# A change to a kernel

A Trainium2 kernel in Tile. Each change is traced through the code before it is run; then its result is given, and at the end why.

## The inputs

From the reference program:

~~~python
kernel_name = 'mk_conv_preact_d2_conv_nchw192_5630f3'
~~~

The reference program's inputs, by name, type and shape:

~~~text
x: float32 [4, 192, 128, 128]
L0_conv_conv1_w: float32 [48, 192]
L0_conv_mag_s_w: float32 [16, 16, 3, 3]
L0_conv_mag_s_b: float32 [16]
L0_conv_mag_f_w: float32 [16, 16]
L0_conv_mag_f_b: float32 [16]
L0_conv_mag_w: float32 [16, 16]
L0_conv_mag_b: float32 [16]
L0_conv_pha_w: float32 [16, 16]
L0_conv_pha_b: float32 [16]
L0_conv_conv_0_w: float32 [16, 16]
L0_conv_conv_0_b: float32 [16]
L0_conv_conv_1_w: float32 [16, 16]
L0_conv_conv_1_b: float32 [16]
L0_conv_conv2_w: float32 [192, 48]
L1_conv_ln_g: float32 [192]
L1_conv_ln_b: float32 [192]
L1_conv_in_proj_w: float32 [768, 192]
L1_conv_conv_w: float32 [384, 1, 4]
L1_conv_conv_b: float32 [384]
L1_conv_x_proj_w: float32 [44, 384]
L1_conv_dt_proj_w: float32 [384, 12]
L1_conv_dt_proj_b: float32 [384]
L1_conv_A_log: float32 [384, 16]
L1_conv_Dp: float32 [384]
L1_conv_out_proj_w: float32 [192, 384]
~~~

## The kernel

This version passes the check below. Parts that the changes do not touch are left out, as marked.

~~~python
import math
from contextlib import ExitStack
import numpy as np
import concourse.bass as bass
import concourse.tile as tile
from concourse import mybir
from concourse.masks import make_identity
F32 = mybir.dt.float32
I32 = mybir.dt.int32
AF = mybir.ActivationFunctionType
ALU = mybir.AluOpType
PSUM = bass.MemoryType.PSUM
DRAM = bass.MemoryType.DRAM
S = 128
C = 192
CH = 96
GROUP = 6
NC = 16
L = S // 2 + 1
LO, HI = 19, 109
WIN = HI - LO
DI = 384
NJ = DI // 128
NS = 16
RANK = 12
T = 512
ROWS = 8
PIECE = ROWS * S
NPIECE = S // ROWS
TWO_PI_HI = 6.28125
TWO_PI_MID = 0.0019350051879882812
TWO_PI_LO = 2.0 * math.pi - TWO_PI_HI - TWO_PI_MID
ROUND = 12582912.0
PI_F32 = 3.1415925
def _bc(ap, axis, n):
    a = ap.unsqueeze(axis)
    shape = list(a.shape)
    shape[axis] = n
    return a.to_broadcast(shape)
def _group_stats(nc, small, psum, g_ones, mv, out, eps):
    ps = psum.tile([CH, 512], F32, name="ps")
    nc.tensor.matmul(ps[:, 0:2], g_ones, mv[:, :, 0], start=True, stop=True)
    nc.vector.tensor_scalar(out[:, :, 0], ps[:, 0:2], 1.0 / GROUP, None, ALU.mult)
    d = small.tile([CH, 2], F32, name="gs_d")
# ... lines 45 to 47 left out
    ps2 = psum.tile([CH, 512], F32, name="ps")
    nc.tensor.matmul(ps2[:, 0:2], g_ones, d, start=True, stop=True)
    v = small.tile([CH, 2], F32, name="gs_v")
# ... lines 51 to 53 left out
def _polar(nc, pool, re, im, n):
    def tmp():
        return pool.tile([128, NC * L], F32, name="u")[:, 0:n]
# ... lines 57 to 81 left out
def _from_polar(nc, pool, half_pi, mag, pha, n):
    def tmp():
        return pool.tile([128, NC * L], F32, name="u")[:, 0:n]
# ... lines 85 to 91 left out
    nc.scalar.activation(co, co, AF.Sin, bias=half_pi, scale=-1.0)
# ... lines 93 to 96 left out
def layer0(tc, x, xmid, st2, w):
    nc = tc.nc
    B = x.shape[0]
    with ExitStack() as ctx:
        def pool(name, bufs, **kw):
            return ctx.enter_context(tc.tile_pool(name=name, bufs=bufs, **kw))
        cp = pool("l0c", 1)
        dram = pool("l0d", 2, space=DRAM)
# ... lines 105 to 113 left out
        def const(name):
            src = w[name]
            t = cp.tile(list(src.shape), F32, name="c_" + name)
            nc.sync.dma_start(out=t, in_=src)
            return t
# ... lines 119 to 122 left out
        half_pi = cp.tile([128, 1], F32, name="half_pi")
        nc.vector.memset(half_pi, math.pi / 2)
        magC = cp.tile([128, 18, WIN + 2], F32, name="magC")
        nc.vector.memset(magC, 0.0)
        dmag = []
        zrow = cp.tile([1, S], F32, name="zrow")
        nc.vector.memset(zrow, 0.0)
        for i in range(min(2, B)):
            d = dram.tile([NC * S + 2, S], F32, name=f"dmag{i}", bufs=1)
# ... lines 132 to 134 left out
        def split(v):
            return v.rearrange("(t p) f -> p t f", p=CH)
        def load(b, p):
            xt = xp.tile([CH, 2, PIECE], F32, name="xt")
            src = x[b].rearrange("c h w -> c (h w)")[:, p * PIECE : (p + 1) * PIECE]
            nc.sync.dma_start(out=xt, in_=split(src))
            return xt
        def bn(st, p, xt):
            for t in range(2):
                for q in range(PIECE // 512):
                    nc.vector.bn_stats(
                        st[:, t, p * (PIECE // 512) + q, :], xt[:, t, q * 512 : (q + 1) * 512]
                    )
        def bn_done(st, out):
            mv = sp.tile([CH, 2, 2], F32, name="mv")
            for t in range(2):
                nc.vector.bn_aggr(mv[:, t, :], st[:, t, :, :])
            _group_stats(nc, sp, psA, g_ones, mv, out, 1e-5)
        def normalized(xt, gst):
            xn = xnp.tile([CH, 2, PIECE], F32, name="xn")
            for t in range(2):
                nc.vector.tensor_scalar(
                    xn[:, t, :], xt[:, t, :], gst[:, t, 0:1], gst[:, t, 1:2],
                    ALU.subtract, ALU.mult,
                )
            return xn
        def analyse(xT, c0, cat, lhs, nl, g):
            z = zp.tile([128, 2, 4, S], F32, name="z")[:, :, :, 0:nl]
            for q in range(2):
                ps = psA.tile([128, 512], F32, name="ps")
# ... lines 165 to 172 left out
            for first, second in ((0, 2), (1, 0)):
                ps = psA.tile([128, 512], F32, name="ps")
# ... lines 175 to 179 left out
        def spectrum(xT, c0, cat, lhs, nl, groups):
            n = 4 * nl * len(groups)
            re = up.tile([128, NC * L], F32, name="u")[:, 0:n]
            im = up.tile([128, NC * L], F32, name="u")[:, 0:n]
            for i, g in enumerate(groups):
                pr, pi = analyse(xT, c0, cat, lhs, nl, g)
                at = slice(4 * nl * i, 4 * nl * (i + 1))
                nc.scalar.copy(re[:, at], pr)
                nc.vector.tensor_scalar(im[:, at], pi, 0.0, None, ALU.add)
                yield
            return _polar(nc, up, re, im, n)
        def by_row(d, c0, nch):
            return d[c0 * S : (c0 + nch) * S, :].rearrange("(c k) l -> k c l", k=S)
        def linear(i, rhs, n):
            ps = psA.tile([128, 512], F32, name="ps")
            nc.tensor.matmul(ps[:, 0:n], bd[:, i, :], rhs, start=True, stop=True)
            return ps[:, 0:n]
        def analysis(b, got):
            st = sp.tile([CH, 2, NPIECE * (PIECE // 512), 6], F32, name="st")
# ... lines 199 to 201 left out
            gst = sp.tile([CH, 2, 2], F32, name="gst")
            bn_done(st, gst)
            xT = imp.tile([128, 2 * NC, S], F32, name="img")
            for p in range(NPIECE):
                xn = normalized(load(b, p), gst)
                ps = psA.tile([128, 512], F32, name="ps")
# ... lines 208 to 219 left out
        def branches(b, got):
            xT = got["xT"]
            dm = dmag[b % len(dmag)]
            dp = dram.tile([NC * S, S], F32, name="dp")
# ... lines 224 to 231 left out
            dh = [dram.tile([NC * S, L], F32, name=f"dh{i}") for i in range(2)]
# ... lines 233 to 237 left out
            magQ = qp.tile([128, 18, S], F32, name="magQ")
# ... lines 239 to 254 left out
            df = [dram.tile([NC * S, S], F32, name=f"df{i}") for i in range(2)]
            dpv = dp.rearrange("(p r) l -> p (r l)", r=16)
            for half in range(2):
                n = 8 * S
                mo = up.tile([128, NC * L], F32, name="u")[:, 0:n]
                po = up.tile([128, NC * L], F32, name="u")[:, 0:n]
                ph = up.tile([128, NC * L], F32, name="u")[:, 0:n]
                nc.sync.dma_start(out=ph, in_=dpv[:, half * n : (half + 1) * n])
                for q in range(2):
# ... lines 264 to 266 left out
                    pss = psA.tile([128, 512], F32, name="ps")
# ... lines 268 to 274 left out
                    f = zp.tile([128, 4, S], F32, name="f")
                    s = zp.tile([128, 4, WIN], F32, name="s")
# ... lines 277 to 282 left out
                    nc.vector.scalar_tensor_tensor(
                        s, v, bdb[:, 0:1], _bc(rm[:, 0, rows], 2, WIN), ALU.add, ALU.mult
                    )
                    nc.vector.tensor_add(fc, fc, s)
                    nc.scalar.activation(
                        mo[:, at], linear(10, f, 512), AF.Identity, bias=bdb[:, 2:3]
                    )
                    nc.scalar.activation(
                        po[:, at], linear(11, ph[:, at], 512), AF.Identity, bias=bdb[:, 3:4]
                    )
                    yield
                for src, dst in zip(_from_polar(nc, up, half_pi, mo, po, n), df):
                    nc.sync.dma_start(
                        out=dst.rearrange("(p r) l -> p (r l)", r=16)[:, half * n : (half + 1) * n],
                        in_=src,
                    )
            n = NC * L
            di = [dram.tile([NC * S, L], F32, name=f"di{i}") for i in range(2)]
            inner = []
            for src in dh:
                t = up.tile([128, NC * L], F32, name="u")
                nc.sync.dma_start(out=t, in_=src.rearrange("(p r) l -> p (r l)", r=16))
                for q in range(4):
                    at = slice(4 * L * q, 4 * L * (q + 1))
                    nc.scalar.activation(
                        t[:, at], linear(12, t[:, at], 4 * L), AF.Identity, bias=bdb[:, 4:5]
                    )
                inner.append(t)
                yield
            for src, dst in zip(_from_polar(nc, up, half_pi, *inner, n), di):
                nc.sync.dma_start(out=dst.rearrange("(p r) l -> p (r l)", r=16), in_=src)
            img = imp.tile([128, 2 * NC, S], F32, name="img")
            for half in range(2):
                fq = [up.tile([128, NC * L], F32, name="u")[:, 0 : 8 * S] for _ in range(2)]
                fq = [t.rearrange("k (c l) -> k c l", c=8) for t in fq]
                for t, src in zip(fq, df):
                    nc.sync.dma_start(out=t, in_=by_row(src, 8 * half, 8))
                for q in range(4):
                    z = zp.tile([128, 2, 2, S], F32, name="zi")
                    ps = psA.tile([128, 512], F32, name="ps")
                    v = ps.rearrange("p (c r l) -> p c r l", c=2, r=2)
                    for cc in range(2):
                        for r in range(2):
                            nc.tensor.matmul(
                                v[:, cc], fq[r][:, 2 * q + cc, :], fi_cat[:, r], start=r == 0, stop=r == 1
                            )
                    nc.scalar.copy(z, v)
                    ps = psA.tile([128, 512], F32, name="ps")
                    v = ps.rearrange("p (c r l) -> p c r l", c=2, r=2)
                    for cc in range(2):
                        for r in range(2):
                            nc.tensor.matmul(
                                v[:, cc], z[:, cc, r, :], fi_cat[:, r], start=r == 0, stop=r == 1
                            )
                    sq = zp.tile([128, 2, 2, S], F32, name="sq")
                    nc.scalar.activation(sq, v, AF.Square)
                    c = 8 * half + 2 * q
                    nc.gpsimd.tensor_add(img[:, c : c + 2, :], sq[:, :, 0, :], sq[:, :, 1, :])
                    yield
            nc.scalar.activation(img[:, 0:NC, :], img[:, 0:NC, :], AF.Sqrt)
            hq = [up.tile([128, NC * L], F32, name="u") for _ in range(2)]
            hq = [t.rearrange("k (c l) -> k c l", c=NC) for t in hq]
            for t, src in zip(hq, di):
                nc.sync.dma_start(out=t, in_=by_row(src, 0, NC))
            for q in range(4):
                po4 = psA.tile([128, 512], F32, name="ps")
                for e in range(2):
                    z = zp.tile([128, 2, 2, S], F32, name="zi")
                    ps = psA.tile([128, 512], F32, name="ps")
                    v = ps.rearrange("p (c r l) -> p c r l", c=2, r=2)
                    for cc in range(2):
                        for r in range(2):
                            nc.tensor.matmul(
                                v[0:L, cc], hq[r][:, 4 * q + 2 * e + cc, :], ri_cat[:, r],
                                start=r == 0, stop=r == 1,
                            )
                    nc.scalar.copy(z[0:L], v[0:L])
                    for cc in range(2):
                        for r in range(2):
                            at = slice((2 * e + cc) * S, (2 * e + cc + 1) * S)
                            nc.tensor.matmul(
                                po4[:, at], z[0:L, cc, r, :], ri_out[:, r, :], start=r == 0, stop=r == 1
                            )
                nc.vector.tensor_copy(
                    img[:, NC + 4 * q : NC + 4 * q + 4, :], po4.rearrange("p (c l) -> p c l", c=4)
                )
                yield
            dimg = dram.tile([2 * NC, S, S], F32, name="dimg")
            nc.sync.dma_start(out=dimg.rearrange("c h w -> h c w"), in_=img)
            got.update(dimg=dimg)
        def synthesis(b, got):
            gst, dimg = got["gst"], got["dimg"]
            st = sp.tile([CH, 2, NPIECE * (PIECE // 512), 6], F32, name="st")
            dflat = dimg.rearrange("c h w -> c (h w)")
            for p in range(NPIECE):
                xt = load(b, p)
                xn = normalized(xt, gst)
                cat = qp.tile([3 * NC, PIECE], F32, name="cat", bufs=2)
                nc.sync.dma_start(out=cat[NC:, :], in_=dflat[:, p * PIECE : (p + 1) * PIECE])
                x0 = qp.tile([NC, PIECE], F32, name="x0", bufs=2)
                for q in range(PIECE // 512):
                    at = slice(q * 512, (q + 1) * 512)
                    ps = psA.tile([128, 512], F32, name="ps")
                    for t in range(2):
                        nc.tensor.matmul(
                            ps[0:NC], w1T[:, t, 0:NC], xn[:, t, at], start=t == 0, stop=t == 1
                        )
                    nc.scalar.copy(x0[:, at], ps[0:NC])
                    ps = psA.tile([128, 512], F32, name="ps")
                    nc.tensor.matmul(ps[0:NC], c0T, x0[:, at], start=True, stop=True)
                    nc.scalar.activation(cat[0:NC, at], ps[0:NC], AF.Identity, bias=c0b)
                    pr = psB.tile([CH, 2, 512], F32, name="pr")
                    for t in range(2):
                        nc.tensor.matmul(
                            pr[:, t, :], w2T[:, t * CH : (t + 1) * CH], cat[:, at], start=True, stop=True
                        )
                    nc.vector.tensor_add(xt[:, :, at], xt[:, :, at], pr)
                bn(st, p, xt)
                nc.gpsimd.dma_start(
                    out=split(xmid[b][:, p * PIECE : (p + 1) * PIECE]), in_=xt
                )
            bn_done(st, st2[:, b])
        got = [{} for _ in range(B)]
        for _ in analysis(0, got[0]):
            pass
        for b in range(B):
            ahead = analysis(b + 1, got[b + 1]) if b + 1 < B else iter(())
            for _ in branches(b, got[b]):
                next(ahead, None)
            for _ in ahead:
                pass
            synthesis(b, got[b])
def layer1(tc, xmid, out, st2, w, n_tok=S * S):
    nc = tc.nc
    B = len(xmid)
    NCHUNK = n_tok // T
    G = 2
    with ExitStack() as ctx:
        def pool(name, bufs, **kw):
            return ctx.enter_context(tc.tile_pool(name=name, bufs=bufs, **kw))
        cp = pool("l1c", 1)
        dram = pool("l1d", 3, space=DRAM)
        xp = pool("l1x", 3)
        lp = pool("l1l", 1)
        fp = pool("l1f", 2)
        tp = pool("l1t", 2)
        bcp = pool("l1b", 2)
        scp = pool("l1s", 4)
        op = pool("l1o", 1)
        ps1 = pool("l1p", 4, space=PSUM)
        psy = pool("l1y", 4, space=PSUM)
        def const(name):
            src = w[name]
            t = cp.tile(list(src.shape), F32, name="c_" + name)
            nc.sync.dma_start(out=t, in_=src)
            return t
        wiT, ln_g, ln_b, xpT, dtT, dtb = (const(k) for k in ("wiT", "ln_g", "ln_b", "xpT", "dtT", "dtb"))
        cw, cb, dp, woT, A = (const(k) for k in ("cw", "cb", "dp", "woT", "A_log"))
        ident = cp.tile([128, 128], F32, name="ident")
        make_identity(nc, ident)
        ones = cp.tile([128, CH], F32, name="ones")
        nc.vector.memset(ones, 1.0)
        eps = cp.tile([128, 1], F32, name="eps")
        nc.vector.memset(eps, 1e-5)
        bxz = cp.tile([128, 2 * NJ], F32, name="bxz")
        ps = ps1.tile([128, 512], F32, name="ps")
        for m in range(2 * NJ):
            for t in range(2):
                nc.tensor.matmul(
                    ps[:, m : m + 1], wiT[:, t, m * 128 : (m + 1) * 128], ln_b[:, t : t + 1],
                    start=t == 0, stop=t == 1,
                )
        nc.vector.tensor_copy(bxz, ps[:, 0 : 2 * NJ])
        for t in range(2):
            nc.vector.tensor_scalar(wiT[:, t, :], wiT[:, t, :], ln_g[:, t : t + 1], None, ALU.mult)
        nc.scalar.activation(A, A, AF.Exp)
        nc.vector.tensor_scalar(A, A, -1.0, None, ALU.mult)
        dcw = cp.tile([128, NJ, 4, 128], F32, name="dcw")
        ddp = cp.tile([128, NJ, 128], F32, name="ddp")
        for j in range(NJ):
            for k in range(4):
                nc.vector.tensor_scalar(dcw[:, j, k, :], ident, cw[:, j, k : k + 1], None, ALU.mult)
            nc.vector.tensor_scalar(ddp[:, j, :], ident, dp[:, j : j + 1], None, ALU.mult)
        last = {}
        def psum():
            return ps1.tile([128, 512], F32, name="ps")
        def front(i, got):
            b, ch = divmod(i, NCHUNK)
            at = slice(ch * T, (ch + 1) * T)
            xm = xp.tile([CH, 2, T], F32, name="xm")
            nc.sync.dma_start(out=xm, in_=xmid[b][:, at].rearrange("(t p) f -> p t f", p=CH))
            s = lp.tile([CH, 2, T], F32, name="s")
            for t in range(2):
                nc.vector.tensor_scalar(
                    s[:, t, :], xm[:, t, :], st2[:, b, t, 0:1], st2[:, b, t, 1:2],
                    ALU.subtract, ALU.mult,
                )
            mu = psum()
            for t in range(2):
                nc.tensor.matmul(mu[0:CH], ones[0:CH, :], s[:, t, :], start=t == 0, stop=t == 1)
            yield
            nc.vector.scalar_tensor_tensor(
                s, _bc(mu[0:CH], 1, 2), -1.0 / C, s, ALU.mult, ALU.add
            )
            sq = lp.tile([CH, 2, T], F32, name="sq")
            nc.scalar.activation(sq, s, AF.Square)
            yield
            var = psum()
            for q in range(4):
                for t in range(2):
                    nc.tensor.matmul(
                        var[:, q : q + 1], sq[:, t, q * 128 : (q + 1) * 128], ones[0:CH, 0:1],
                        start=t == 0, stop=t == 1,
                    )
            rs = tp.tile([128, 4], F32, name="rs")
            nc.scalar.activation(rs, var[:, 0:4], AF.Sqrt, bias=eps, scale=1.0 / C)
            nc.vector.reciprocal(rs, rs)
            dg = lp.tile([128, 4, 128], F32, name="dg")
            nc.vector.tensor_tensor(dg, _bc(ident, 1, 4), _bc(rs, 2, 128), ALU.mult)
            rb = psum()
            for q in range(4):
                nc.tensor.matmul(
                    rb[0:CH, q * 128 : (q + 1) * 128], ones, dg[:, q, :], start=True, stop=True
                )
            yield
            nc.vector.tensor_tensor(s, s, _bc(rb[0:CH], 1, 2), ALU.mult)
            xs = fp.tile([128, NJ, T + 3], F32, name="xs")
            if ch == 0:
                nc.gpsimd.memset(xs[:, :, 0:3], 0.0)
            else:
                nc.gpsimd.tensor_copy(xs[:, :, 0:3], last["xs"][:, :, T : T + 3])
            last["xs"] = xs
            zs = fp.tile([128, NJ, T], F32, name="zs")
            u = fp.tile([128, NJ, T], F32, name="u")
            def in_proj(m):
                pp = psum()
                for t in range(2):
                    nc.tensor.matmul(
                        pp, wiT[:, t, m * 128 : (m + 1) * 128], s[:, t, :], start=t == 0, stop=t == 1
                    )
                return pp
            for j in range(NJ):
                nc.scalar.activation(xs[:, j, 3:], in_proj(j), AF.Identity, bias=bxz[:, j : j + 1])
            yield
            for j in range(NJ):
                pc = psum()
                for k in range(4):
                    nc.tensor.matmul(
                        pc, dcw[:, j, k, :], xs[:, j, k : k + T], start=k == 0, stop=k == 3
                    )
                nc.scalar.activation(u[:, j, :], pc, AF.Silu, bias=cb[:, j : j + 1])
            for j in range(NJ):
                nc.scalar.activation(
                    zs[:, j, :], in_proj(NJ + j), AF.Silu, bias=bxz[:, NJ + j : NJ + j + 1]
                )
            yield
            px = psum()
            for j in range(NJ):
                nc.tensor.matmul(
                    px[0 : RANK + 2 * NS], xpT[:, j, :], u[:, j, :], start=j == 0, stop=j == NJ - 1
                )
            xd = tp.tile([RANK + 2 * NS, T], F32, name="xd")
            nc.scalar.copy(xd, px[0 : RANK + 2 * NS])
            dbc = dram.tile([2, NS, T], F32, name="dbc")
            nc.sync.dma_start(out=dbc.rearrange("a s t -> (a s) t"), in_=xd[RANK:, :])
            yield
            dt = fp.tile([128, NJ, T], F32, name="dt")
            dtu = fp.tile([128, NJ, T], F32, name="dtu")
            for j in range(NJ):
                pd = psum()
                nc.tensor.matmul(
                    pd, dtT[:, j * 128 : (j + 1) * 128], xd[0:RANK, :], start=True, stop=True
                )
                e = tp.tile([128, T], F32, name="e")
                r = tp.tile([128, T], F32, name="r")
                nc.scalar.activation(e, pd, AF.Abs, bias=dtb[:, j : j + 1])
                nc.scalar.activation(dt[:, j, :], pd, AF.Relu, bias=dtb[:, j : j + 1])
                nc.scalar.activation(e, e, AF.Exp, scale=-1.0)
                nc.vector.tensor_scalar(r, e, 1.0, -1.0, ALU.add, ALU.add)
                nc.gpsimd.tensor_sub(r, e, r)
                nc.scalar.activation(e, e, AF.Ln, bias=1.0)
                nc.gpsimd.tensor_add(r, r, e)
                nc.gpsimd.tensor_add(dt[:, j, :], dt[:, j, :], r)
                nc.gpsimd.tensor_mul(dtu[:, j, :], dt[:, j, :], u[:, j, :])
                yield
            got.update(xm=xm, zs=zs, u=u, dt=dt, dtu=dtu, dbc=dbc)
        def back(i, got):
            b, ch = divmod(i, NCHUNK)
            dt, dtu, u, zs, xm, dbc = (got[k] for k in ("dt", "dtu", "u", "zs", "xm", "dbc"))
            py = [psy.tile([128, T], F32, name="py") for _ in range(NJ)]
            carry = tp.tile([128, NJ, NS], F32, name="carry")
            before = last.get("carry")
            for sg in range(NS // G):
                bc = bcp.tile([128, 2, G, T], F32, name="bc")
                nc.sync.dma_start(
                    out=bc, in_=dbc[:, sg * G : (sg + 1) * G, :].partition_broadcast(128)
                )
                for j in range(NJ):
                    da = scp.tile([128, G, T], F32, name="da")
                    db = scp.tile([128, G, T], F32, name="db")
                    h = scp.tile([128, G, T], F32, name="h")
                    for g in range(G):
                        st = sg * G + g
                        nc.scalar.activation(
                            da[:, g, :], dt[:, j, :], AF.Exp, scale=A[:, j, st : st + 1]
                        )
                    nc.vector.tensor_tensor(db, _bc(dtu[:, j, :], 1, G), bc[:, 0], ALU.mult)
                    for g in range(G):
                        st = sg * G + g
                        nc.vector.tensor_tensor_scan(
                            h[:, g, :], da[:, g, :], db[:, g, :],
                            0.0 if ch == 0 else before[:, j, st : st + 1], ALU.mult, ALU.add,
                        )
                    nc.gpsimd.tensor_copy(carry[:, j, sg * G : (sg + 1) * G], h[:, :, T - 1])
                    eng = nc.gpsimd if (sg * NJ + j) % 4 == 3 else nc.vector
                    eng.tensor_tensor(db, h, bc[:, 1], ALU.mult)
                    for g in range(G):
                        nc.tensor.matmul(
                            py[j], ident, db[:, g, :], start=sg == 0 and g == 0, stop=False
                        )
                    yield
            last["carry"] = carry
            yg = op.tile([128, NJ, T], F32, name="yg")
            for j in range(NJ):
                nc.tensor.matmul(py[j], ddp[:, j, :], u[:, j, :], start=False, stop=True)
                nc.vector.tensor_mul(yg[:, j, :], py[j], zs[:, j, :])
            o = op.tile([CH, 2, T], F32, name="o", bufs=2)
            for t in range(2):
                po = psum()
                for j in range(NJ):
                    nc.tensor.matmul(
                        po[0:CH], woT[:, j, t * CH : (t + 1) * CH], yg[:, j, :],
                        start=j == 0, stop=j == NJ - 1,
                    )
                nc.vector.tensor_add(o[:, t, :], po[0:CH], xm[:, t, :])
            nc.gpsimd.dma_start(
                out=out[b][:, ch * T : (ch + 1) * T].rearrange("(t p) f -> p t f", p=CH), in_=o
            )
        total = B * NCHUNK
        got = [{} for _ in range(total)]
        for _ in front(0, got[0]):
            pass
        for i in range(total):
            ahead = front(i + 1, got[i + 1]) if i + 1 < total else iter(())
            for n, _ in enumerate(back(i, got[i])):
                if n % 2 == 0:
                    next(ahead, None)
            for _ in ahead:
                pass
            got[i] = None
def _transforms():
    n = S
    def conv(a, k):
        m = a.shape[-1] + k.shape[0] - 1
        return np.fft.ifft(np.fft.fft(a, n=m, axis=-1) * np.fft.fft(k, n=m))
    def fractional(f):
        a = 0.5
        alpha = a * math.pi / 2
        y = np.zeros((len(f), 2 * n - 1), complex)
        y[:, ::2] = f
        fi = conv(y, np.sinc(np.arange(-(2 * n - 3), 2 * n - 2) / 2.0))[:, 2 * n - 3 : 4 * n - 4]
        fi = np.pad(fi, ((0, 0), (n - 1, n - 1)))
        k = np.arange(-2 * n + 2, 2 * n - 1)
        chirp = np.exp(-1j * math.pi / n * math.tan(alpha / 2) / 4 * k**2)
        c = math.pi / n / math.sin(alpha) / 4
        m = np.arange(-(4 * n - 4), 4 * n - 3)
        r = conv(chirp * fi, np.exp(1j * c * m**2))[:, 4 * n - 4 : 8 * n - 7]
        r = chirp * r * math.sqrt(c / math.pi)
        return np.exp(-1j * (1 - a) * math.pi / 4) * r[:, n - 1 : 3 * n - 2 : 2]
    eye = np.eye(n)
    order = (np.arange(n) + n // 2) % n
    back = np.argsort(order)
    centred = (np.fft.ifft(eye[:, order], axis=-1) * math.sqrt(n))[:, back]
    fT = fractional(eye)
    gT = fractional(centred)
    k = np.outer(np.arange(n), np.arange(n)) % n
    co, si = np.cos(2 * np.pi * np.arange(n) / n), np.sin(2 * np.pi * np.arange(n) / n)
    co[[n // 4, 3 * n // 4]] = 0.0
    si[[0, n // 2]] = 0.0
    co, si = co[k], si[k]
    twice = np.full((L, 1), 2.0)
    twice[[0, L - 1]] = 1.0
    def both(re, im):
        return np.stack([np.concatenate([re, im], 1), np.concatenate([-im, re], 1)], 1)
    got = {
        "fr_cat": np.concatenate([fT.real, fT.imag], 1),
        "fr_lhs": np.stack([fT.real, fT.imag, -fT.imag], 1),
        "fi_cat": both(gT.real, gT.imag),
        "rf_cat": np.concatenate([co[:, :L], -si[:, :L]], 1),
        "rf_lhs": np.stack([co, -si, si], 1),
        "ri_cat": both(co / n, si / n),
        "ri_out": np.stack([twice * co[:L] / n, -twice * si[:L] / n], 1),
    }
    rows = np.arange(8)[:, None] * 16 - 1 + np.arange(18)[None]
    inside = ((rows >= LO) & (rows < HI)).astype(np.float32)
    got["rowmask"] = np.tile(np.stack([inside, 1 - inside], 1), (NC, 1, 1))
    c = np.arange(CH) // GROUP
    got["g_ones"] = c[:, None] == c[None]
    return {k: np.ascontiguousarray(v, np.float32) for k, v in got.items()}
def _laid_out(i):
    f = {k.removeprefix("L0_conv_").removeprefix("L1_conv_"): np.asarray(v) for k, v in i.items()}
    def by_half(a):
        return np.swapaxes(a.reshape(2, CH, *a.shape[1:]), 0, 1)
    def by_tile(a):
        return np.swapaxes(a.reshape(NJ, 128, *a.shape[1:]), 0, 1)
    taps = [f["mag_s_w"][:, :, r, c] for r in range(3) for c in range(3)]
    mats = taps + [f["mag_f_w"], f["mag_w"], f["pha_w"], f["conv_1_w"]]
    bd = np.zeros((NC, 8, len(mats), NC, 8), np.float32)
    for m, a in enumerate(mats):
        for blk in range(8):
            bd[:, blk, m, :, blk] = a.T
    biases = [f[k] for k in ("mag_s_b", "mag_f_b", "mag_b", "pha_b", "conv_1_b")]
    got = {
        "x": f["x"],
        "w1T": by_half(f["conv1_w"].T),
        "w2T": f["conv2_w"].T,
        "c0T": f["conv_0_w"].T,
        "c0b": f["conv_0_b"][:, None],
        "bd": bd.reshape(128, len(mats), 128),
        "bdb": np.stack([np.repeat(b, 8) for b in biases], 1),
        "wiT": by_half(f["in_proj_w"].T),
        "ln_g": by_half(f["ln_g"]),
        "ln_b": by_half(f["ln_b"]),
        "xpT": by_tile(f["x_proj_w"].T),
        "dtT": f["dt_proj_w"].T,
        "dtb": by_tile(f["dt_proj_b"]),
        "cw": by_tile(f["conv_w"][:, 0, :]),
        "cb": by_tile(f["conv_b"]),
        "dp": by_tile(f["Dp"]),
        "woT": by_tile(f["out_proj_w"].T),
        "A_log": by_tile(f["A_log"]),
    }
    return {k: np.ascontiguousarray(v) for k, v in got.items()}
def program(tc, x, out, w):
    B = x.shape[0]
    with (
        tc.tile_pool(name="keep", bufs=1) as keep,
        tc.tile_pool(name="mid", bufs=1, space=DRAM) as mid,
    ):
        st2 = keep.tile([CH, B, 2, 2], F32, name="st2")
        xmid = [mid.tile([C, S * S], F32, name=f"xmid{b}") for b in range(B)]
        layer0(tc, x, xmid, st2, w)
        layer1(tc, xmid, [out[b].rearrange("c h w -> c (h w)") for b in range(B)], st2, w)
def kernel(**inputs):
    import concourse.bacc as bacc
    from concourse.bass_utils import run_bass_kernel_spmd
    nc = bacc.Bacc("TRN2", target_bir_lowering=False, num_devices=1)
    arrays, aps = {}, {}
    for name, a in {**_laid_out(inputs), **_transforms()}.items():
        arrays[f"in_{name}"] = a
        aps[name] = nc.dram_tensor(f"in_{name}", a.shape, mybir.dt.from_np(a.dtype), kind="ExternalInput").ap()
    out = nc.dram_tensor("out_0", aps["x"].shape, F32, kind="ExternalOutput").ap()
    with tile.TileContext(nc) as tc:
        program(tc, aps["x"], out, aps)
    r = run_bass_kernel_spmd(nc, [arrays], core_ids=[0])
    return r.results[0]["out_0"]
~~~

## The check

Each version is built for the chip and then run in the instruction-level simulator with its race detector on. The run must end, and the outputs must be finite and agree with the reference within bounds. A version can fail by a data race, a semaphore race, a deadlock, NaN or inf, wrong values, a read of memory that it has not written, or a refusal by the build. The simulator fills memory that was never written with NaN and refuses most reads of bytes that still belong to an earlier tile. Tile gives a tile its slot at its first write; tiles of one tag take their slots in the order in which the code first writes them, while other ready work may be reordered; a deadlock over slots is found when the kernel is built.

## Change 1, to the kernel above

~~~diff
--- before.py
+++ after.py
@@ -424,13 +424,15 @@
         dram = pool("l1d", 3, space=DRAM)
         xp = pool("l1x", 3)
         lp = pool("l1l", 1)
-        fp = pool("l1f", 2)
+        jp = pool("l1j", 4)
         tp = pool("l1t", 2)
-        bcp = pool("l1b", 2)
+        bcp = pool("l1b", NS // G)
         scp = pool("l1s", 4)
         op = pool("l1o", 1)
-        ps1 = pool("l1p", 4, space=PSUM)
-        psy = pool("l1y", 4, space=PSUM)
+        ps1 = pool("l1p", 2, space=PSUM)
+        psd = pool("l1q", 1, space=PSUM)
+        psa = pool("l1a", 3, space=PSUM)
+        psy = pool("l1y", 2, space=PSUM)
         def const(name):
             src = w[name]
             t = cp.tile(list(src.shape), F32, name="c_" + name)
@@ -444,6 +446,10 @@
         nc.vector.memset(ones, 1.0)
         eps = cp.tile([128, 1], F32, name="eps")
         nc.vector.memset(eps, 1e-5)
+        nmr = cp.tile([CH, B, 2], F32, name="nmr")
+        nc.vector.scalar_tensor_tensor(
+            nmr, st2[:, :, :, 0], -1.0, st2[:, :, :, 1], ALU.mult, ALU.mult
+        )
         bxz = cp.tile([128, 2 * NJ], F32, name="bxz")
         ps = ps1.tile([128, 512], F32, name="ps")
         for m in range(2 * NJ):
@@ -463,20 +469,32 @@
             for k in range(4):
                 nc.vector.tensor_scalar(dcw[:, j, k, :], ident, cw[:, j, k : k + 1], None, ALU.mult)
             nc.vector.tensor_scalar(ddp[:, j, :], ident, dp[:, j : j + 1], None, ALU.mult)
+        halo = cp.tile([128, NJ, 3], F32, name="halo")
         last = {}
         def psum():
             return ps1.tile([128, 512], F32, name="ps")
-        def front(i, got):
+        total = B * NCHUNK
+        NG = NS // G
+        NGR = NJ * NG
+        got = [{} for _ in range(total)]
+        def load_x(i):
             b, ch = divmod(i, NCHUNK)
-            at = slice(ch * T, (ch + 1) * T)
             xm = xp.tile([CH, 2, T], F32, name="xm")
-            nc.sync.dma_start(out=xm, in_=xmid[b][:, at].rearrange("(t p) f -> p t f", p=CH))
+            nc.sync.dma_start(
+                out=xm, in_=xmid[b][:, ch * T : (ch + 1) * T].rearrange("(t p) f -> p t f", p=CH)
+            )
+            got[i]["xm"] = xm
+        def front(i):
+            b, ch = divmod(i, NCHUNK)
+            g = got[i]
+            xm = g["xm"]
             s = lp.tile([CH, 2, T], F32, name="s")
             for t in range(2):
-                nc.vector.tensor_scalar(
-                    s[:, t, :], xm[:, t, :], st2[:, b, t, 0:1], st2[:, b, t, 1:2],
-                    ALU.subtract, ALU.mult,
-                )
+                nc.scalar.activation(
+                    s[:, t, :], xm[:, t, :], AF.Identity,
+                    bias=nmr[:, b, t : t + 1], scale=st2[:, b, t, 1:2],
+                )
+            yield
             mu = psum()
             for t in range(2):
                 nc.tensor.matmul(mu[0:CH], ones[0:CH, :], s[:, t, :], start=t == 0, stop=t == 1)
@@ -484,6 +502,7 @@
             nc.vector.scalar_tensor_tensor(
                 s, _bc(mu[0:CH], 1, 2), -1.0 / C, s, ALU.mult, ALU.add
             )
+            yield
             sq = lp.tile([CH, 2, T], F32, name="sq")
             nc.scalar.activation(sq, s, AF.Square)
             yield
@@ -494,11 +513,14 @@
                         var[:, q : q + 1], sq[:, t, q * 128 : (q + 1) * 128], ones[0:CH, 0:1],
                         start=t == 0, stop=t == 1,
                     )
+            yield
             rs = tp.tile([128, 4], F32, name="rs")
             nc.scalar.activation(rs, var[:, 0:4], AF.Sqrt, bias=eps, scale=1.0 / C)
+            yield
             nc.vector.reciprocal(rs, rs)
             dg = lp.tile([128, 4, 128], F32, name="dg")
             nc.vector.tensor_tensor(dg, _bc(ident, 1, 4), _bc(rs, 2, 128), ALU.mult)
+            yield
             rb = psum()
             for q in range(4):
                 nc.tensor.matmul(
@@ -506,14 +528,7 @@
                 )
             yield
             nc.vector.tensor_tensor(s, s, _bc(rb[0:CH], 1, 2), ALU.mult)
-            xs = fp.tile([128, NJ, T + 3], F32, name="xs")
-            if ch == 0:
-                nc.gpsimd.memset(xs[:, :, 0:3], 0.0)
-            else:
-                nc.gpsimd.tensor_copy(xs[:, :, 0:3], last["xs"][:, :, T : T + 3])
-            last["xs"] = xs
-            zs = fp.tile([128, NJ, T], F32, name="zs")
-            u = fp.tile([128, NJ, T], F32, name="u")
+            yield
             def in_proj(m):
                 pp = psum()
                 for t in range(2):
@@ -521,115 +536,198 @@
                         pp, wiT[:, t, m * 128 : (m + 1) * 128], s[:, t, :], start=t == 0, stop=t == 1
                     )
                 return pp
+            xs = lp.tile([128, NJ, T + 3], F32, name="xs")
+            if ch == 0:
+                nc.gpsimd.memset(xs[:, :, 0:3], 0.0)
+            else:
+                nc.gpsimd.tensor_copy(xs[:, :, 0:3], halo)
             for j in range(NJ):
-                nc.scalar.activation(xs[:, j, 3:], in_proj(j), AF.Identity, bias=bxz[:, j : j + 1])
-            yield
-            for j in range(NJ):
+                pp = in_proj(j)
+                yield
+                nc.scalar.activation(xs[:, j, 3:], pp, AF.Identity, bias=bxz[:, j : j + 1])
+            nc.gpsimd.tensor_copy(halo, xs[:, :, T : T + 3])
+            def conv(j):
                 pc = psum()
                 for k in range(4):
                     nc.tensor.matmul(
                         pc, dcw[:, j, k, :], xs[:, j, k : k + T], start=k == 0, stop=k == 3
                     )
-                nc.scalar.activation(u[:, j, :], pc, AF.Silu, bias=cb[:, j : j + 1])
-            for j in range(NJ):
-                nc.scalar.activation(
-                    zs[:, j, :], in_proj(NJ + j), AF.Silu, bias=bxz[:, NJ + j : NJ + j + 1]
-                )
-            yield
+                return pc
+            u = g["u"] = [jp.tile([128, T], F32, name="u", bufs=5) for _ in range(NJ)]
+            zs = g["zs"] = [jp.tile([128, T], F32, name="zs") for _ in range(NJ)]
+            def silu_u(j, pc):
+                nc.scalar.activation(u[j], pc, AF.Silu, bias=cb[:, j : j + 1])
+            def silu_z(j, pp):
+                nc.scalar.activation(zs[j], pp, AF.Silu, bias=bxz[:, NJ + j : NJ + j + 1])
+            a = conv(0)
+            yield
+            c = conv(1)
+            yield
+            silu_u(0, a)
+            silu_u(1, c)
+            a = conv(2)
+            yield
+            c = in_proj(NJ)
+            yield
+            silu_u(2, a)
+            silu_z(0, c)
             px = psum()
             for j in range(NJ):
                 nc.tensor.matmul(
-                    px[0 : RANK + 2 * NS], xpT[:, j, :], u[:, j, :], start=j == 0, stop=j == NJ - 1
-                )
+                    px[0 : RANK + 2 * NS], xpT[:, j, :], u[j], start=j == 0, stop=j == NJ - 1
+                )
+            yield
             xd = tp.tile([RANK + 2 * NS, T], F32, name="xd")
             nc.scalar.copy(xd, px[0 : RANK + 2 * NS])
-            dbc = dram.tile([2, NS, T], F32, name="dbc")
+            dbc = g["dbc"] = dram.tile([2, NS, T], F32, name="dbc")
             nc.sync.dma_start(out=dbc.rearrange("a s t -> (a s) t"), in_=xd[RANK:, :])
             yield
-            dt = fp.tile([128, NJ, T], F32, name="dt")
-            dtu = fp.tile([128, NJ, T], F32, name="dtu")
-            for j in range(NJ):
+            dt = g["dt"] = [jp.tile([128, T], F32, name="dt") for _ in range(NJ)]
+            dtu = g["dtu"] = [jp.tile([128, T], F32, name="dtu") for _ in range(NJ)]
+            def dt_proj(j):
                 pd = psum()
                 nc.tensor.matmul(
                     pd, dtT[:, j * 128 : (j + 1) * 128], xd[0:RANK, :], start=True, stop=True
                 )
-                e = tp.tile([128, T], F32, name="e")
-                r = tp.tile([128, T], F32, name="r")
-                nc.scalar.activation(e, pd, AF.Abs, bias=dtb[:, j : j + 1])
-                nc.scalar.activation(dt[:, j, :], pd, AF.Relu, bias=dtb[:, j : j + 1])
-                nc.scalar.activation(e, e, AF.Exp, scale=-1.0)
-                nc.vector.tensor_scalar(r, e, 1.0, -1.0, ALU.add, ALU.add)
-                nc.gpsimd.tensor_sub(r, e, r)
-                nc.scalar.activation(e, e, AF.Ln, bias=1.0)
-                nc.gpsimd.tensor_add(r, r, e)
-                nc.gpsimd.tensor_add(dt[:, j, :], dt[:, j, :], r)
-                nc.gpsimd.tensor_mul(dtu[:, j, :], dt[:, j, :], u[:, j, :])
-                yield
-            got.update(xm=xm, zs=zs, u=u, dt=dt, dtu=dtu, dbc=dbc)
-        def back(i, got):
-            b, ch = divmod(i, NCHUNK)
-            dt, dtu, u, zs, xm, dbc = (got[k] for k in ("dt", "dtu", "u", "zs", "xm", "dbc"))
-            py = [psy.tile([128, T], F32, name="py") for _ in range(NJ)]
-            carry = tp.tile([128, NJ, NS], F32, name="carry")
-            before = last.get("carry")
-            for sg in range(NS // G):
-                bc = bcp.tile([128, 2, G, T], F32, name="bc")
-                nc.sync.dma_start(
-                    out=bc, in_=dbc[:, sg * G : (sg + 1) * G, :].partition_broadcast(128)
-                )
-                for j in range(NJ):
-                    da = scp.tile([128, G, T], F32, name="da")
-                    db = scp.tile([128, G, T], F32, name="db")
-                    h = scp.tile([128, G, T], F32, name="h")
-                    for g in range(G):
-                        st = sg * G + g
-                        nc.scalar.activation(
-                            da[:, g, :], dt[:, j, :], AF.Exp, scale=A[:, j, st : st + 1]
-                        )
-                    nc.vector.tensor_tensor(db, _bc(dtu[:, j, :], 1, G), bc[:, 0], ALU.mult)
-                    for g in range(G):
-                        st = sg * G + g
-                        nc.vector.tensor_tensor_scan(
-                            h[:, g, :], da[:, g, :], db[:, g, :],
-                            0.0 if ch == 0 else before[:, j, st : st + 1], ALU.mult, ALU.add,
-                        )
-                    nc.gpsimd.tensor_copy(carry[:, j, sg * G : (sg + 1) * G], h[:, :, T - 1])
-                    eng = nc.gpsimd if (sg * NJ + j) % 4 == 3 else nc.vector
-                    eng.tensor_tensor(db, h, bc[:, 1], ALU.mult)
-                    for g in range(G):
-                        nc.tensor.matmul(
-                            py[j], ident, db[:, g, :], start=sg == 0 and g == 0, stop=False
-                        )
-                    yield
-            last["carry"] = carry
-            yg = op.tile([128, NJ, T], F32, name="yg")
-            for j in range(NJ):
-                nc.tensor.matmul(py[j], ddp[:, j, :], u[:, j, :], start=False, stop=True)
-                nc.vector.tensor_mul(yg[:, j, :], py[j], zs[:, j, :])
+                return pd
+            def softplus(j, pd):
+                nc.scalar.activation(dt[j], pd, AF.Softplus, bias=dtb[:, j : j + 1])
+                nc.vector.tensor_mul(dtu[j], dt[j], u[j])
+            a, c = dt_proj(0), dt_proj(1)
+            yield
+            softplus(0, a)
+            softplus(1, c)
+            a = dt_proj(2)
+            yield
+            softplus(2, a)
+            a, c = in_proj(NJ + 1), in_proj(NJ + 2)
+            yield
+            silu_z(1, a)
+            silu_z(2, c)
+        def load_bc(i, sg):
+            t = bcp.tile([128, 2, G, T], F32, name="bc")
+            nc.sync.dma_start(
+                out=t, in_=got[i]["dbc"][:, sg * G : (sg + 1) * G, :].partition_broadcast(128)
+            )
+            got[i]["bc", sg] = t
+        def inputs(n, k):
+            g = got[n]
+            j, sg = divmod(k, NG)
+            if sg == 0:
+                g["dp"] = psd.tile([128, T], F32, name="dp")
+                nc.scalar.copy(g["dp"], g["dtu"][j])
+            db = scp.tile([128, G, T], F32, name="db")
+            if 2 * k % 5 < 2:
+                nc.gpsimd.tensor_tensor(db, _bc(g["dtu"][j], 1, G), g["bc", sg][:, 0], ALU.mult)
+            else:
+                nc.vector.tensor_tensor(db, _bc(g["dp"], 1, G), g["bc", sg][:, 0], ALU.mult)
+            g["db", k] = db
+        states = [(n, k, q) for n in range(total) for k in range(NGR) for q in range(G)]
+        das = {}
+        def decay(at):
+            if at < len(states):
+                n, k, q = states[at]
+                j, sg = divmod(k, NG)
+                st = sg * G + q
+                das[at] = psa.tile([128, T], F32, name="da")
+                nc.scalar.activation(das[at], got[n]["dt"][j], AF.Exp, scale=A[:, j, st : st + 1])
+        def scans(pos, n, k):
+            g = got[n]
+            j, sg = divmod(k, NG)
+            ch = n % NCHUNK
+            if k == 0:
+                g["carry"] = tp.tile([128, NJ, NS], F32, name="carry")
+                g["before"], last["carry"] = last.get("carry"), g["carry"]
+            db = g.pop(("db", k))
+            h = scp.tile([128, G, T], F32, name="h", bufs=3)
+            for q in range(G):
+                st = sg * G + q
+                nc.vector.tensor_tensor_scan(
+                    h[:, q, :], das.pop(G * pos + q), db[:, q, :],
+                    0.0 if ch == 0 else g["before"][:, j, st : st + 1], ALU.mult, ALU.add,
+                )
+                decay(G * pos + q + 3)
+            nc.scalar.copy(g["carry"][:, j, sg * G : (sg + 1) * G], h[:, :, T - 1])
+            hc = scp.tile([128, G, T], F32, name="hc", bufs=3)
+            nc.gpsimd.tensor_tensor(hc, h, g["bc", sg][:, 1], ALU.mult)
+            g["hc", k] = hc
+        def sums(n, k):
+            g = got[n]
+            j, sg = divmod(k, NG)
+            if sg == 0:
+                g["py", j] = psy.tile([128, T], F32, name="py")
+            py, hc = g["py", j], g.pop(("hc", k))
+            for q in range(G):
+                nc.tensor.matmul(py, ident, hc[:, q, :], start=sg == 0 and q == 0, stop=False)
+            if sg == NG - 1:
+                nc.tensor.matmul(py, ddp[:, j, :], g["u"][j], start=False, stop=True)
+        def gate(n, j):
+            g = got[n]
+            yg = g["yg", j] = op.tile([128, T], F32, name="yg", bufs=3)
+            nc.vector.tensor_mul(yg, g["py", j], g["zs"][j])
+        def finish(n):
+            b, ch = divmod(n, NCHUNK)
+            g = got[n]
             o = op.tile([CH, 2, T], F32, name="o", bufs=2)
             for t in range(2):
                 po = psum()
                 for j in range(NJ):
                     nc.tensor.matmul(
-                        po[0:CH], woT[:, j, t * CH : (t + 1) * CH], yg[:, j, :],
+                        po[0:CH], woT[:, j, t * CH : (t + 1) * CH], g["yg", j],
                         start=j == 0, stop=j == NJ - 1,
                     )
-                nc.vector.tensor_add(o[:, t, :], po[0:CH], xm[:, t, :])
-            nc.gpsimd.dma_start(
+                yield
+                nc.vector.tensor_add(o[:, t, :], po[0:CH], g["xm"][:, t, :])
+            nc.sync.dma_start(
                 out=out[b][:, ch * T : (ch + 1) * T].rearrange("(t p) f -> p t f", p=CH), in_=o
             )
-        total = B * NCHUNK
-        got = [{} for _ in range(total)]
-        for _ in front(0, got[0]):
-            pass
-        for i in range(total):
-            ahead = front(i + 1, got[i + 1]) if i + 1 < total else iter(())
-            for n, _ in enumerate(back(i, got[i])):
-                if n % 2 == 0:
-                    next(ahead, None)
-            for _ in ahead:
+            got[n] = None
+        order = [(n, k) for n in range(total) for k in range(NGR)]
+        with tc.manual_schedule():
+            load_x(0)
+            if total > 1:
+                load_x(1)
+            for _ in front(0):
                 pass
-            got[i] = None
+            for sg in range(NG):
+                load_bc(0, sg)
+            for pos in range(2):
+                inputs(*order[pos])
+            for at in range(3):
+                decay(at)
+            ahead = front(1) if total > 1 else iter(())
+            for _ in range(2):
+                next(ahead, None)
+            tail = iter(())
+            for pos, (n, k) in enumerate(order):
+                j, sg = divmod(k, NG)
+                if pos + 2 < len(order):
+                    inputs(*order[pos + 2])
+                scans(pos, n, k)
+                if pos:
+                    sums(*order[pos - 1])
+                if sg == 1 and pos > 1:
+                    m, q = order[pos - 2]
+                    gate(m, q // NG)
+                    if q == NGR - 1:
+                        tail = finish(m)
+                if k in (3, 4, 5):
+                    next(tail, None)
+                if k == NGR - 2:
+                    for _ in ahead:
+                        pass
+                    ahead = front(n + 2) if n + 2 < total else iter(())
+                next(ahead, None)
+                if k == NGR - 8 and n + 2 < total:
+                    load_x(n + 2)
+                if k >= NGR - 7 and n + 1 < total:
+                    load_bc(n + 1, k - (NGR - 7))
+                if k == 0 and n:
+                    load_bc(n, NG - 1)
+            sums(*order[-1])
+            gate(total - 1, NJ - 1)
+            for _ in finish(total - 1):
+                pass
 def _transforms():
     n = S
     def conv(a, k):
~~~

### Trace

1. The diff, hunk by hunk.
- Pools: `fp` goes and `jp` (4) appears. `bcp` goes from 2 to `NS // G` = 8. PSUM becomes `ps1` 2, `psd` 1, `psa` 3, `psy` 2.
- `nmr` [96, B, 2] is computed from `st2`; `halo` [128, 3, 3] is a new tile in `cp`.
- `load_x` is split from `front`. The first affine moves to ScalarE, and extra yields are added.
- `xs` moves to `lp` (1 slot). `u`, `zs`, `dt`, `dtu` become per-j tiles. Softplus replaces the Abs/Relu/Exp/Ln chain.
- `back` becomes `inputs`, `decay`, `scans`, `sums`, `gate`, `finish`, with loop order j outer and sg inner. `da` and a copy of `dtu` live in PSUM.
- The driver runs under `tc.manual_schedule()`.

2. Space. Does PSUM fit? 2+1+3+2 = 8 banks; every tile is [128, 512] fp32 = 2 KiB. Layer 0's pools close with its `ExitStack`. It fits exactly.
SBUF in bytes per partition, small tiles rounded to 32: constants 19680 (`wiT` 6144, `dcw` 6144, `woT` 2304, `dtT` and `ddp` 1536 each, the rest small). `xp` 12288. `lp` 4096+4096+2048+6208 = 16448. `jp` 5·2048 + 3·4·2048 = 34816. `tp` 2·(32+2048+192) = 4544. `bcp` 8·8192 = 65536. `scp` 16384+12288+12288 = 40960. `op` 6144+8192 = 14336. The total is 208608, plus a small `st2`. The Trainium skill gives about 208 KiB usable, 212992. About 4.3 KB remains; rounding small tiles to 128 would add about 1.5 KB and still fit.

3. Operand legality. `scan` takes `da` from PSUM and `db` from SBUF: one PSUM tensor input, which the Trainium skill's PSUM page permits. The VectorE product reads `dp` (PSUM) and `bc` (SBUF). The GpSimd branch reads `g["dtu"][j]`, not `dp`, and `hc` reads `h` and `bc`; no GpSimd operand is in PSUM. ScalarE writes fp32 into `dp` and `da`. All compute operands start at partition 0, so no quadrant mismatch arises.

4. Arithmetic of `nmr`: (mean·−1)·rstd, and `scale*x + bias` = x·rstd − mean·rstd, equal to the old form. `_group_stats` is partly left out, but `normalized` uses the same index 0 as mean and 1 as multiplier. Softplus(x) equals relu(x) + ln(1+exp(−|x|)); the old `r` added only a rounding correction. Whether the build accepts `AF.Softplus` and at what precision is not settled by the Trainium skill, whose function list is open-ended. This stays a residual.

5. Front segments between yields, counted: 1 `s`; 2 `mu`; 3 centre; 4 `sq`; 5 `var`; 6 `rs`; 7 `dg`; 8 `rb`; 9 scale; 10 pp0; 11 pp1; 12 pp2; 13 xs2, halo, conv0; 14 conv1; 15 two silus, conv2; 16 in_proj(3); 17 u2, z0, `px`; 18 `xd`, `dbc`; 19 two dt_proj; 20 two softplus, third; 21 softplus 2, two in_proj; 22 two silus. Segments 1 and 2 of front(n+1) run at k=22, 23 of the chunk before n (before the loop for n=0), then chunk n runs segment k+3 at k. Segment 22 ends at k=19.

6. Do two `ps` slots suffice, with `finish` interleaved? k=2 writes `var`. k=3: `next(tail)` writes po0, then segment 6 reads `var`. k=4 reads po0 and writes po1. k=5 reads po1, then segment 8 writes `rb`. At most two are live. In segments 13–14 conv0 and conv1 are both live; 15 reads both before conv2; 17 reads both before `px`; 20 reads both before the third; 21 reads it before writing two. Each release precedes the third request in code order.

7. `bc`, 8 slots. Chunk n reads group s last in `scans` at k=16+s. `load_bc(n+1, k-17)` runs at k=17..23 and group 7 at the next k=0. Each load follows its slot's last reader by one trip. `dbc` of n+1 exists from k=15 (segment 18). First use: `inputs(n+1, 0)` at k=22 finds group 0 from k=17; `inputs(n+1, 7)` at k=5 finds group 7 from k=0. Every read has its writer.

8. Per-j tiles.
- `u`, 5 slots: n+1 writes u0, u1 at k=12 into the two spare, u2 at k=14 into u0 of n, last read by the `ddp` matmul at k=8. One chunk later, u0 and u1 need u1 and u2 of n, read at k=16 and the next k=0.
- `zs`, 4: z0 at k=14 takes the spare; z1, z2 at k=19 need gates of k=9 and k=17.
- `dt`, 4: last Exp of dt0 is state 15, issued after scan 12, k=6; dt1 at k=14. New dt0, dt1 come at k=17, dt2 at k=18.
- `dtu`: last reads at k=5, 13, 21; writes at k=17, 18. All closed by order.

9. Scan pipeline. `decay` 0..2 fill three `da` slots; scan `at` precedes `decay(at+3)`. At k=22, q=1 the index is 48, chunk n+1's first state, whose `dt` exists since k=17. Keys `G*pos+q` match the `states` order. `db`: positions pos, pos+1, pos+2 are live, 3 of 4 slots. `hc` has two live of 3. `dp` has one slot: its rewrite at k=8 follows the reads through k=7 in `inputs` order, and the DVE reads gate the ACT write.
`carry`, 2 slots: chunk n reads carry n−1 through k=23; carry n+1 is first written after. State order changed but each (j, st) column is still written once and read by the next chunk; at ch==0 the initial value is 0.0.

10. `py`, 2 slots: j=0 starts at trip k=1, j=1 at k=9 just before gate 0, j=2 at k=17 after gate 0 freed its bank. Accumulation begins with start only at sg=0, q=0 and ends with `ddp`; each group owns its bank. The three `yg` of n are read at k=3 and 4 of n+1, before yg0 of n+1 at k=9. `got[n] = None` happens at k=5 after `sums(n,23)` at k=0 and `gate(n,2)` at k=1. At the end the explicit `sums`, `gate`, `finish` close the last chunk.

11. `xs` and `halo`. Is the single `xs` rewritten too soon? It is written at k=7 for the next chunk; its earlier convs ended a chunk before. `halo` is copied after all three `xs` activations, and read at the next chunk's segment 10; ch==0 uses memset. `xm`: load n+2 at k=16 makes three live; n−1 was finished at k=5.

12. Manual order could deadlock only if a request preceded its release in code order. Steps 6 to 11 show no such request, and the tile dependencies still supply waits between engines.

13. Forecast: no fault is found. The riskiest new access is the `bc` refill at k=17+s, closed by `if k >= NGR - 7` following the read in `scans` one trip earlier. Residual doubt lies in `AF.Softplus`, and in the narrow SBUF margin. The version is expected to pass.

Verdict before the run: it passes the check (chance of passing: 80 in 100).

### Result

The version passed the check. It also gave the right result on a Trainium2 chip.

## Why change 1 passed

A near version deadlocked:

~~~text
DeadlockException: Deadlock detected!
Tile u_7412 (needed by I-7494, InstActivation from kernel.py::559) is waiting for a slot of tag 'u' (without tag= or offset=, a tile's tag is its name) of pool 'l1j' (bufs=4); all of that tag's slots are held by u_7117, u_7118, u_7410, u_7411.
Tile ps_7496 (needed by I-7497, InstMatmult from kernel.py::576) is waiting for a slot of tag 'ps' (without tag= or offset=, a tile's tag is its name) of pool 'l1p' (bufs=2); all of that tag's slots are held by ps_7456, ps_7475.
If the tiles on a line above must be live at the same time, raise bufs= for their tag or give some of them another tag.
  line 833, in kernel: with tile.TileContext(nc) as tc:
~~~

From that version to this one:

~~~diff
--- before.py
+++ after.py
@@ -554,5 +554,5 @@
                     )
                 return pc
-            u = g["u"] = [jp.tile([128, T], F32, name="u") for _ in range(NJ)]
+            u = g["u"] = [jp.tile([128, T], F32, name="u", bufs=5) for _ in range(NJ)]
             zs = g["zs"] = [jp.tile([128, T], F32, name="zs") for _ in range(NJ)]
             def silu_u(j, pc):
~~~

The place that decides between the two versions is the `u` tag. In the loop over chunk n, `front(n+1)` writes u0 and u1 at k=12 and u2, by `silu_u(2, a)`, at k=14. Chunk n's u0 is last read by the `ddp` matmul of `sums(n, 7)` at k=8, but its u1 by that of `sums(n, 15)` at k=16.

With four slots u0 takes the spare, u1 takes chunk n's u0, and u2 needs chunk n's u1: requested at k=14, released at k=16. The message agrees. `u_7412` waits in an `InstActivation` while `u_7117` and `u_7118` (likely chunk 0's u1 and u2) and `u_7410` and `u_7411` (likely chunk 1's u0 and u1) hold the slots. Its second line follows: the blocked `silu_u(2, a)` and the `silu_z(0, c)` behind it leave both `ps` slots held, so a matmul, likely that of `px`, waits. The `ddp` release is written after it.

`name="u", bufs=5` gives two spares, so u2 reuses chunk n's u0, free since k=8. The deciding rule, from the message and the code's fixed order: a slot's release must not be written after a request that needs it where that release is held behind the blocked request or behind work that it holds up. The build found the deadlock, so the near version gave no program for a chip.

The trace in hindsight. The forecast was right. Step 8 decided it: "u2 at k=14 into u0 of n, last read by the `ddp` matmul at k=8", which is the reuse that the fifth slot makes possible. Step 12 gives the general form.

One false number, also in step 8: `dtu` "last reads at k=5, 13, 21". `inputs(n, 7)` has 2·7 % 5 = 4 and reads `dp`; the last GpSimd read of dtu0 is `inputs(n, 5)` at k=3. The later two are right, and the rewrites at k=17 and 18 stay safe.

Step 4 leaned on the partly left-out `_group_stats` and left `AF.Softplus` open. The pass and the chip run settle that and the SBUF margin.

To carry over. When a kernel under a manual schedule splits a tile per j and prefetches the next chunk, list for each tag the trip of every first write and of the last read of the tile whose slot it takes, and check that the read is written earlier.
